# Softmax denominators of the first cross-attention: both head groups summed in one PSUM region, one reciprocal, spread by a VectorE shuffle

A Trainium2 kernel in raw Bass, reviewed for correctness before it was run.

## The reference

~~~python
import numpy as np
import jax
import jax.numpy as jnp
def _softmax(x, axis=-1):
    return jax.nn.softmax(x, axis=axis)
def _gelu(x):
    return jax.nn.gelu(x, approximate=True)
def _silu(x):
    return jax.nn.silu(x)
def _sigmoid(x):
    return jax.nn.sigmoid(x)
def _layernorm(x, axis=-1, eps=1e-05):
    m = jnp.mean(x, axis=axis, keepdims=True)
    v = jnp.var(x, axis=axis, keepdims=True)
    return (x - m) / jnp.sqrt(v + eps)
def _scatter_add(tgt, idx, src, axis=0):
    return tgt.at[idx].add(src)
def _segment_sum(src, seg, n):
    return jax.ops.segment_sum(src, seg, n)
kernel_name = 'mk_xattn_ffn_d2_seqx_r4_950988'
def setup_inputs(seed: int=0):
    np.random.seed(seed)
    _w = jnp.asarray
    def _rec_inputs():
        import jax
        import jax.numpy as jnp
        _rk = jax.random.key(seed)
        x = -0.0003929 + 0.9999 * jax.random.normal(jax.random.fold_in(_rk, 1), (2, 1024, 256), jnp.float32)
        _lenS = 1024 - jax.random.randint(jax.random.fold_in(_rk, 7), (2,), 0, max(1, 1024 // 4) + 1, jnp.int32)
        _lenS2 = 64 - jax.random.randint(jax.random.fold_in(_rk, 8), (2,), 0, max(1, 64 // 4) + 1, jnp.int32)
        _ctx_768P = jax.random.normal(jax.random.fold_in(_rk, 11), (2, 16, 192), jnp.float32)
        _ctx_768c = jax.random.dirichlet(jax.random.fold_in(_rk, 511), 0.3 * jnp.ones((16,), jnp.float32), (2, 64))
        _ctx_768t = jnp.einsum('bsk,bkd->bsd', _ctx_768c, _ctx_768P)
        _ctx_768t = _ctx_768t * jax.lax.rsqrt(jnp.mean(jnp.square(_ctx_768t)) + 1e-12) * 0.953939
        ctx_768 = -0.00055796 + 0.999787 * (_ctx_768t + 0.3 * jax.random.normal(jax.random.fold_in(_rk, 611), (2, 64, 192), jnp.float32))
        return (x, ctx_768)
    x, ctx_768 = _rec_inputs()
    def _L0_xattn_setup():
        import jax, jax.numpy as jnp
        import numpy as np
        IMAGE_DIM = 256
        TEXT_DIM = 192
        NUM_HEADS = 16
        HEAD_DIM = IMAGE_DIM // NUM_HEADS
        key = jax.random.key(seed)
        ks = jax.random.split(key, 14)
        B, N, M = (4, 1024, 128)
        s_img = 1.0 / np.sqrt(IMAGE_DIM)
        s_txt = 1.0 / np.sqrt(TEXT_DIM)
        s_ff = 1.0 / np.sqrt(2 * IMAGE_DIM)
        return {'x': jax.random.normal(ks[0], (B, N, IMAGE_DIM), jnp.float32), 'y': jax.random.normal(ks[1], (B, M, TEXT_DIM), jnp.float32), 'Wq': jax.random.normal(ks[2], (IMAGE_DIM, IMAGE_DIM), jnp.float32) * s_img, 'bq': jax.random.normal(ks[3], (IMAGE_DIM,), jnp.float32) * s_img, 'Wk': jax.random.normal(ks[4], (TEXT_DIM, IMAGE_DIM), jnp.float32) * s_txt, 'bk': jax.random.normal(ks[5], (IMAGE_DIM,), jnp.float32) * s_txt, 'Wv': jax.random.normal(ks[6], (TEXT_DIM, IMAGE_DIM), jnp.float32) * s_txt, 'bv': jax.random.normal(ks[7], (IMAGE_DIM,), jnp.float32) * s_txt, 'W1': jax.random.normal(ks[8], (IMAGE_DIM, 2 * IMAGE_DIM), jnp.float32) * s_img, 'b1': jax.random.normal(ks[9], (2 * IMAGE_DIM,), jnp.float32) * s_img, 'W2': jax.random.normal(ks[10], (2 * IMAGE_DIM, IMAGE_DIM), jnp.float32) * s_ff, 'b2': jax.random.normal(ks[11], (IMAGE_DIM,), jnp.float32) * s_ff}
    _L0_xattn_all = _L0_xattn_setup()
    _L0_xattn_in = {k: v for k, v in _L0_xattn_all.items() if k in ('Wq', 'bq', 'Wk', 'bk', 'Wv', 'bv', 'W1', 'b1', 'W2', 'b2')}
    del _L0_xattn_all
    def _L0_ffn_setup():
        import jax, jax.numpy as jnp
        import numpy as np
        B, S, D_MODEL, D_FF, E, R, TOP_K = (4, 512, 256, 1024, 8, 16, 2)
        key = jax.random.key(seed)
        ks = jax.random.split(key, 9)
        sd = 1.0 / np.sqrt(D_MODEL)
        return {'hidden_states': jax.random.normal(ks[0], (B, S, D_MODEL), jnp.float32), 'wi': jax.random.normal(ks[1], (D_FF, D_MODEL), jnp.float32) * sd, 'bi': jax.random.normal(ks[2], (D_FF,), jnp.float32) * 0.01, 'wo': jax.random.normal(ks[3], (D_MODEL, D_FF), jnp.float32) * (1.0 / np.sqrt(D_FF)), 'bo': jax.random.normal(ks[4], (D_MODEL,), jnp.float32) * 0.01, 'lora_A': jax.random.normal(ks[5], (E, R, D_MODEL), jnp.float32) * sd, 'lora_B': jax.random.normal(ks[6], (E, D_FF, R), jnp.float32) * 0.02, 'gate_w': jax.random.normal(ks[7], (E, D_MODEL), jnp.float32) * sd, 'gate_b': jax.random.normal(ks[8], (E,), jnp.float32) * 0.01}
    _L0_ffn_all = _L0_ffn_setup()
    _L0_ffn_in = {k: v for k, v in _L0_ffn_all.items() if k in ('wi', 'bi', 'wo', 'bo', 'lora_A', 'lora_B', 'gate_w', 'gate_b')}
    del _L0_ffn_all
    def _L1_xattn_setup():
        import jax, jax.numpy as jnp
        import numpy as np
        B, LQ, LK = (4, 512, 512)
        D1, D2, H = (256, 192, 256)
        key = jax.random.key(seed)
        ks = jax.random.split(key, 9)
        s1, s2, sh = (1.0 / np.sqrt(D1), 1.0 / np.sqrt(D2), 1.0 / np.sqrt(H))
        return {'query': jax.random.normal(ks[0], (B, LQ, D1), jnp.float32), 'key': jax.random.normal(ks[1], (B, LK, D2), jnp.float32), 'value': jax.random.normal(ks[2], (B, LK, D2), jnp.float32), 'Wq': jax.random.normal(ks[3], (D1, H), jnp.float32) * s1, 'bq': jax.random.normal(ks[4], (H,), jnp.float32) * s1, 'Wk': jax.random.normal(ks[5], (D2, H), jnp.float32) * s2, 'bk': jax.random.normal(ks[6], (H,), jnp.float32) * s2, 'Wv': jax.random.normal(ks[7], (D2, H), jnp.float32) * s2, 'bv': jax.random.normal(ks[8], (H,), jnp.float32) * s2}
    _L1_xattn_all = _L1_xattn_setup()
    _L1_xattn_in = {k: v for k, v in _L1_xattn_all.items() if k in ('Wq', 'bq', 'Wk', 'bk', 'Wv', 'bv')}
    del _L1_xattn_all
    def _L1_ffn_setup():
        import jax, jax.numpy as jnp
        import numpy as np
        R = 64
        key = jax.random.key(seed)
        k1, k2, k3 = jax.random.split(key, 3)
        B, S, D_IN, D_OUT = (8, 1024, 256, 256)
        x = jax.random.normal(k1, (B, S, D_IN), dtype=jnp.float32)
        weight = jax.random.normal(k2, (D_OUT, D_IN), dtype=jnp.float32) * (1.0 / np.sqrt(D_IN))
        disha = jax.random.normal(k3, (R, D_OUT), dtype=jnp.float32) * 0.01
        return {'x': x, 'weight': weight, 'disha': disha}
    _L1_ffn_all = _L1_ffn_setup()
    _L1_ffn_in = {k: v for k, v in _L1_ffn_all.items() if k in ('weight', 'disha')}
    del _L1_ffn_all
    return {'x': x, 'ctx_768': ctx_768, 'L0_xattn_Wq': _L0_xattn_in['Wq'], 'L0_xattn_bq': _L0_xattn_in['bq'], 'L0_xattn_Wk': _L0_xattn_in['Wk'], 'L0_xattn_bk': _L0_xattn_in['bk'], 'L0_xattn_Wv': _L0_xattn_in['Wv'], 'L0_xattn_bv': _L0_xattn_in['bv'], 'L0_xattn_W1': _L0_xattn_in['W1'], 'L0_xattn_b1': _L0_xattn_in['b1'], 'L0_xattn_W2': _L0_xattn_in['W2'], 'L0_xattn_b2': _L0_xattn_in['b2'], 'L0_ffn_wi': _L0_ffn_in['wi'], 'L0_ffn_bi': _L0_ffn_in['bi'], 'L0_ffn_wo': _L0_ffn_in['wo'], 'L0_ffn_bo': _L0_ffn_in['bo'], 'L0_ffn_lora_A': _L0_ffn_in['lora_A'], 'L0_ffn_lora_B': _L0_ffn_in['lora_B'], 'L0_ffn_gate_w': _L0_ffn_in['gate_w'], 'L0_ffn_gate_b': _L0_ffn_in['gate_b'], 'L1_xattn_Wq': _L1_xattn_in['Wq'], 'L1_xattn_bq': _L1_xattn_in['bq'], 'L1_xattn_Wk': _L1_xattn_in['Wk'], 'L1_xattn_bk': _L1_xattn_in['bk'], 'L1_xattn_Wv': _L1_xattn_in['Wv'], 'L1_xattn_bv': _L1_xattn_in['bv'], 'L1_ffn_weight': _L1_ffn_in['weight'], 'L1_ffn_disha': _L1_ffn_in['disha']}
def reference(x, ctx_768, L0_xattn_Wq, L0_xattn_bq, L0_xattn_Wk, L0_xattn_bk, L0_xattn_Wv, L0_xattn_bv, L0_xattn_W1, L0_xattn_b1, L0_xattn_W2, L0_xattn_b2, L0_ffn_wi, L0_ffn_bi, L0_ffn_wo, L0_ffn_bo, L0_ffn_lora_A, L0_ffn_lora_B, L0_ffn_gate_w, L0_ffn_gate_b, L1_xattn_Wq, L1_xattn_bq, L1_xattn_Wk, L1_xattn_bk, L1_xattn_Wv, L1_xattn_bv, L1_ffn_weight, L1_ffn_disha):
    import jax
    import jax.numpy as jnp
    def _L0_xattn_ref(x, y, Wq, bq, Wk, bk, Wv, bv, W1, b1, W2, b2):
        import jax, jax.numpy as jnp
        import numpy as np
        IMAGE_DIM = 256
        TEXT_DIM = 192
        NUM_HEADS = 16
        HEAD_DIM = IMAGE_DIM // NUM_HEADS
        B, N, _ = x.shape
        M = y.shape[1]
        q = (x @ Wq + bq).reshape(B, N, NUM_HEADS, HEAD_DIM)
        k = (y @ Wk + bk).reshape(B, M, NUM_HEADS, HEAD_DIM)
        v = (y @ Wv + bv).reshape(B, M, NUM_HEADS, HEAD_DIM)
        scale = 1.0 / np.sqrt(HEAD_DIM)
        scores = jnp.einsum('bnhd,bmhd->bhnm', q, k) * scale
        attn = jax.nn.softmax(scores, axis=-1)
        out = jnp.einsum('bhnm,bmhd->bnhd', attn, v).reshape(B, N, IMAGE_DIM)
        h = jax.nn.relu(out @ W1 + b1)
        return h @ W2 + b2
    def _L0_ffn_ref(hidden_states, wi, bi, wo, bo, lora_A, lora_B, gate_w, gate_b):
        import jax, jax.numpy as jnp
        import numpy as np
        B, S, D_MODEL, D_FF, E, R, TOP_K = (4, 512, 256, 1024, 8, 16, 2)
        logits = jnp.einsum('bsd,ed->bse', hidden_states, gate_w) + gate_b
        scores = jax.nn.softmax(logits, axis=-1)
        top_v, top_i = jax.lax.top_k(scores, TOP_K)
        val_sum = top_v.sum(axis=-1)
        out = jnp.zeros_like(hidden_states)
        for e in range(E):
            count = (top_i == e).sum(axis=-1).astype(hidden_states.dtype)
            gate = count * val_sum
            inter = jnp.einsum('bsd,fd->bsf', hidden_states, wi) + bi + jnp.einsum('bsr,fr->bsf', jnp.einsum('bsd,rd->bsr', hidden_states, lora_A[e]), lora_B[e])
            h = jax.nn.relu(inter)
            expert_out = jnp.einsum('bsf,df->bsd', h, wo) + bo
            out = out + gate[..., None] * expert_out
        return out
    def _L1_xattn_ref(query, key, value, Wq, bq, Wk, bk, Wv, bv):
        import jax, jax.numpy as jnp
        import numpy as np
        B, LQ, LK = (4, 512, 512)
        D1, D2, H = (256, 192, 256)
        q = jnp.einsum('bqd,dh->bqh', query, Wq) + bq
        k = jnp.einsum('bkd,dh->bkh', key, Wk) + bk
        v = jnp.einsum('bkd,dh->bkh', value, Wv) + bv
        scores = jnp.einsum('bqh,bkh->bqk', q, k)
        weights = jax.nn.softmax(scores, axis=-1)
        return jnp.einsum('bqk,bkh->bqh', weights, v)
    def _L1_ffn_ref(x, weight, disha):
        import jax, jax.numpy as jnp
        import numpy as np
        R = 64
        result = jnp.einsum('bsd,od->bso', x, weight)
        r = disha.shape[0]
        pooled = x.reshape(*x.shape[:-1], x.shape[-1] // r, r).sum(axis=-2)
        return result + pooled @ disha
    x = x + _L0_xattn_ref(_layernorm(x, axis=-1), ctx_768, L0_xattn_Wq, L0_xattn_bq, L0_xattn_Wk, L0_xattn_bk, L0_xattn_Wv, L0_xattn_bv, L0_xattn_W1, L0_xattn_b1, L0_xattn_W2, L0_xattn_b2)
    x = x + _L0_ffn_ref(_layernorm(x, axis=-1), L0_ffn_wi, L0_ffn_bi, L0_ffn_wo, L0_ffn_bo, L0_ffn_lora_A, L0_ffn_lora_B, L0_ffn_gate_w, L0_ffn_gate_b)
    x = x + _L1_xattn_ref(_layernorm(x, axis=-1), ctx_768, ctx_768, L1_xattn_Wq, L1_xattn_bq, L1_xattn_Wk, L1_xattn_bk, L1_xattn_Wv, L1_xattn_bv)
    x = x + _L1_ffn_ref(_layernorm(x, axis=-1), L1_ffn_weight, L1_ffn_disha)
    return x
_drawn_inputs = setup_inputs
def setup_inputs(seed=0):
    import zlib
    import numpy as np
    out = dict(_drawn_inputs(seed))
    spreads = {}
    factors = {'L0_xattn_bq': 3.462,
     'L0_xattn_bk': 8.0,
     'L0_ffn_bi': 6.053,
     'L0_ffn_bo': 2.822,
     'L0_ffn_gate_b': 7.941,
     'L1_xattn_bk': 8.0}
    for name, (base, spread) in spreads.items():
        noise = np.random.default_rng([zlib.crc32(name.encode()), seed]).standard_normal(out[name].shape)
        drawn = base * np.exp(spread * noise) if base else spread * noise
        out[name] = jnp.asarray(drawn.astype(out[name].dtype))
    for name, factor in factors.items():
        out[name] = (out[name] * factor).astype(out[name].dtype)
    return out
~~~

## The kernel before

This version passed the check below.

Parts that the change does not touch are left out, as marked.

~~~python
import numpy as np
import concourse.bass as bass
import concourse.mybir as mybir
F32 = mybir.dt.float32
F32R = mybir.dt.float32r
U32 = mybir.dt.uint32
ALU = mybir.AluOpType
ACT = mybir.ActivationFunctionType
AX = mybir.AxisListType
P = 128
BATCH, SEQ, D = 2, 1024, 256
KEYS, DC = 64, 192
HEADS = 16
HD = D // HEADS
F1 = 512
DFF, EXPERTS, RANK = 1024, 8, 16
T = 256
NT = T // P
NBLK = BATCH * SEQ // T
TURNED = 3
BPB = SEQ // T
KC = D // P
PAIRS = HEADS // 2
PW = 2 * HD
GPC = P // PW
MXW = 2 * HEADS
CK = DC // 2
NF1 = F1 // P
NFF = DFF // P
GA = EXPERTS * RANK + EXPERTS
SROWS = 3 * PW + HEADS
EPS = 1e-5
SCALE = float(HD) ** -0.5
DPAIRS = PAIRS // 2
NDF = NFF // 2
NDH = NF1 // 2
KV_S = PAIRS * P
HPC = HEADS // KC
KV_B = KC * HPC * KEYS
WIDTHS = {"wq": KC * D, "ga": KC * GA, "w1": KC * F1, "w2": NF1 * D, "lb": DFF, "wi": KC * DFF, "wo": NFF * D}
CHUNKS = {"wq": KC, "ga": KC, "w1": KC, "w2": NF1, "lb": 1, "wi": KC, "wo": NFF}
HIGH_ORDER = ["wq", "w1", "w2", "wi", "ga", "lb", "wo"]
GW = 2 * KEYS + D
SY = KEYS + D
SCORE, LINEAR = (0, D), (KEYS, 0)
FIRST = [("ident", P), ("cols", 20), ("kmask", 8), ("pmask", 2)]
KEPT = [("ones_pair", PW), ("b2row", D), ("gbrow", EXPERTS), ("eid", P)]
VROWS = [("vmask", D), ("bvrow0", D)]
PASSING = [("bvrow1", D), ("wq1t", KC * D)]
BQ, B1, BI, BK0, BK1, BQ1 = 0, 2, 6, 14, 16, 18
def build(nc, io):
    sb = lambda name, shape, dt=F32: nc.alloc_sbuf_tensor(name, [shape[0], int(np.prod(shape[1:]))], dt)
    sems = {}
    def sem(name):
        if name not in sems:
            sems[name] = nc.alloc_semaphore(name)
        return sems[name]
    def r3(t, a, lo=0, hi=None, rows=P):
        v = t[0:rows, lo:hi] if hi is not None else t[0:rows, lo:]
        return v.rearrange("p (a n) -> p a n", a=a)
    def pair(name, a, width):
        return tuple(r3(sb(f"{name}_{hl}", [P, width], F32R), a) for hl in "hl")
    def here():
        return -(-nc.sbuf_base // 32) * 32
    def over(name, shape, dt, offset):
        return nc.alloc_sbuf_tensor_at(name, [shape[0], int(np.prod(shape[1:]))], dt, offset=offset)
    room = here()
    hid_h = sb("hid_h", [P, NFF * T], F32R)
# ... lines 69 to 72 left out
    XTC = pair("xtc", KC, KC * T)
    AT = pair("at", 2, 2 * T)
    ET = pair("et", 1, P)
    ET_END = pair("et_end", 1, P)
# ... lines 77 to 79 left out
    XTF = pair("xtf", KC, KC * T)
    am = sb("am", [P, 3 * T])
    xn2 = sb("xn2", [P, NT * D])
    wh, wl, raw = {}, {}, {}
    for n, width in WIDTHS.items():
        wh[n] = sb(n + "_h", [P, width], F32R)
        at = here()
        wl[n] = sb(n + "_l", [P, width], F32R)
        raw[n] = over("raw_" + n, [P, width], F32, at)
    WH = {n: r3(wh[n], CHUNKS[n]) for n in WIDTHS}
    WL = {n: r3(wl[n], CHUNKS[n]) for n in WIDTHS}
    def views(t, parts):
        out, at = {}, 0
        for n, width in parts:
            out[n] = t[:, at:at + width]
            at += width
        return out
    first = sb("first", [P, sum(n for _, n in FIRST)])
    kept = sb("kept", [P, sum(n for _, n in KEPT)])
    ident, cols, kmask, pmask = (views(first, FIRST)[n] for n, _ in FIRST)
    ones_pair, b2row, gbrow, eid = (views(kept, KEPT)[n] for n, _ in KEPT)
    nbi = sb("nbi", [P, NFF])
    crow = sb("crow", [P, D])
    mhalf = sb("mhalf", [P, NT])
    zeros = sb("zeros", [P, T])
    ks = sb("ks", [SROWS, BATCH * KV_S], F32R)
    KS = r3(ks, BATCH * PAIRS, rows=SROWS)
    kb = sb("kb", [P, BATCH * KV_B], F32R)
    KB = r3(kb, BATCH * KC)
    v0 = sb("v0", [P, BATCH * D])
    gw_h = sb("gw_h", [P, KC * GW], F32R)
    gw_l = sb("gw_l", [P, KC * GW], F32R)
    gw = sb("gw", [P, KC * GW])
    GWR, GWS = r3(gw, KC), (r3(gw_h, KC), r3(gw_l, KC))
    vv_h, vv_l = sb("vv_h", [P, BATCH * 2 * D], F32R), sb("vv_l", [P, BATCH * 2 * D], F32R)
    VV = (r3(vv_h, 2 * BATCH), r3(vv_l, 2 * BATCH))
    v1 = sb("v1", [P, BATCH * D])
    v1t = sb("v1t", [P, BATCH * D])
    late = sb("late", [P, 2 * D])
    avg = sb("avg", [P, 1])
    y = sb("y", [P, NT * SY])
    YS = r3(y, NT)
    YB = [YS[:, :, at:at + D] for at in LINEAR]
# ... lines 123 to 127 left out
    XIN, XMID, XG = r3(xin, NT), r3(xmid, NT), r3(xg, NT)
    XN = {j: r3(t, NT) for j, t in ((1, xn1), (2, xn2))}
    XTA = pair("xta", KC, KC * T)
    XT, Q32 = r3(xn1, KC), r3(qs, KC)
    SCALES = scales[:, :].rearrange("p (n t) -> p t n", t=NT)
    QU = pair("qu", KC, KC * T)
    OA = pair("oa", KC, KC * T)
    hs_h = sb("hs_h", [P, NF1 * T], F32R)
    hs_at = here()
    hs_l = sb("hs_l", [P, NF1 * T], F32R)
    hs32 = over("hs32", [P, NF1 * T], F32, hs_at)
    HS, HS32 = (r3(hs_h, NF1), r3(hs_l, NF1)), r3(hs32, NF1)
    stack = sb("stack", [SROWS, PAIRS * T], F32R)
    QS = r3(stack, PAIRS, rows=SROWS)
    mx = sb("mx", [P, NT * MXW])
    MX = r3(mx, NT)[:, :, 0:HEADS]
    ex = sb("ex", [P, PAIRS * T])
    EX = r3(ex, PAIRS)
    rec, o32 = sb("rec", [P, KC * T]), sb("o32", [P, KC * T])
    REC, O32 = r3(rec, KC), r3(o32, KC)
    lnst = {j: (sb(f"st{j}", [P, NT * 6]), sb(f"mv{j}", [P, NT * 2]), sb(f"ve{j}", [P, NT]), sb(f"nm{j}", [P, NT]),
                sb(f"rs{j}", [P, NT]), sb(f"nmr{j}", [P, NT])) for j in (1, 2, 3, 4)}
    lg, srt, srtd, srte = (sb(n, [P, NT * EXPERTS]) for n in ("lg", "srt", "srtd", "srte"))
    idx = sb("idx", [P, NT * EXPERTS], U32)
    idxf = sb("idxf", [P, NT * EXPERTS])
    gsum, grec, gnum, gate = (sb(n, [P, NT]) for n in ("gsum", "grec", "gnum", "gate"))
    sc1 = sb("sc1", [P, NT * KEYS])
    SC1 = r3(sc1, NT)
    mx1, sum1, rec1 = (sb(n, [P, NT]) for n in ("mx1", "sum1", "rec1"))
    place = [room]
    def temp(name, shape, dt=F32):
        n = int(np.prod(shape[1:]))
        t = over(name, shape, dt, place[0])
        place[0] += -(-4 * n // 32) * 32
        assert place[0] <= room_end, (name, place[0] - room_end)
        return t
    a1 = temp("a1", [CK, 2 * D + 2 * BATCH * KEYS])
    kv0 = temp("kv0", [CK, 2 * D + 2 * BATCH * 2 * KEYS])
    kv1 = temp("kv1", [CK, 2 * 2 * D])
    vrows = temp("vrows", [P, sum(n for _, n in VROWS)])
    vmask, bvrow0 = (views(vrows, VROWS)[n] for n, _ in VROWS)
    passing = temp("passing", [P, sum(n for _, n in PASSING)])
    bvrow1, wq1t = (views(passing, PASSING)[n] for n, _ in PASSING)
    kt0_h, kt0_l = temp("kt0_h", [P, KC * P], F32R), temp("kt0_l", [P, KC * P], F32R)
    kd_h, kd_l = temp("kd_h", [P, BATCH * KC * P], F32R), temp("kd_l", [P, BATCH * KC * P], F32R)
    kt1 = temp("kt1", [P, KC * P])
    CTX, CTXD, WK1, WV1 = 2 * D, 2 * D, 0, 2 * D
    dr_scales = nc.dram_tensor("dr_scales", (T,), F32, kind="Internal").ap()
    dr_kd = [[nc.dram_tensor(f"dr_kd{hl}{b}", (P, KC * P), F32, kind="Internal").ap() for b in range(BATCH)]
             for hl in "hl"]
    psT, psI, psS, psP = (nc.alloc_psum_tensor(n, [P, 1024], F32) for n in ("psT", "psI", "psS", "psP"))
    T_, I_, S_, P_ = (lambda k, t=t: t[:, 512 * k:512 * k + 512] for t in (psT, psI, psS, psP))
    BANKS = (I_(0), I_(1), S_(0), S_(1))
    TURN, SCORES, ETS = (T_(0), S_(0)), (T_(1), S_(1)), (ET, ET_END)
# ... lines 182 to 184 left out
    S = sem
    block = nc.Block()
    with block:
        @block.sync
        def _(sp):
# ... lines 190 to 211 left out
            def stack_q(b, r, groups=range(GPC)):
                half = (0, 1, 0)[r]
                sp.wait_ge(S("ql" if half else "qh"), (b + 1) * KC)
                for g in groups:
                    dst = stack[PW * r:PW * r + PW, :].rearrange("p (m g n) -> p m g n", m=KC, g=GPC)[:, :, g, :]
                    sp.dma_start(as32(dst), as32(QU[half][PW * g:PW * g + PW, :, :])).then_inc(S(f"qstack{r}"), 16)
            def keys_out(hl, b):
                sp.wait_ge(S("kd_h" if hl == 0 else "kd_l"), KC)
                at = slice(b * KC * P, (b + 1) * KC * P)
                sp.dma_start(dr_kd[hl][b], as32((kd_h, kd_l)[hl][:, at])).then_inc(S(f"kd_out{hl}"), 16)
            def keys_in(hl, r, b):
                dst = as32(ks[PW * r:PW * r + PW, b * KV_S:(b + 1) * KV_S])
                sp.dma_start(dst.rearrange("p (m g n) -> p m g n", g=GPC, n=P),
                             dr_kd[hl][b].rearrange("(g p) (m n) -> p m g n", g=GPC, n=P)).then_inc(S(f"ks{b}"), 16)
# ... lines 226 to 228 left out
            sp.dma_start(first[:, :], io["first"]).then_inc(S("ld_first"), 16)
            sp.dma_start(kept[:, :], io["kept"]).then_inc(S("ld_kept"), 16)
            sp.dma_start(kv0[:, :], io["kv0"]).then_inc(S("ld_kv0"), 16)
            sp.dma_start(vrows[:, :], io["vrows"]).then_inc(S("ld_vrows"), 16)
# ... lines 233 to 273 left out
        def _(pe):
            mm = nc.tensor.matmul
            def three(out, lhs, rhs, chunks, passes=range(3), start=True, stop=True, **kw):
                n = len(chunks)
                for q in passes:
                    a, b = ((0, 0), (1, 0), (0, 1))[q]
                    for k, c in enumerate(chunks):
                        last = mm(out, lhs(a, c), rhs(b, c), start=start and q == 0 and k == 0,
                                  stop=stop and q == 2 and k == n - 1, **kw)
                return last
            def passes(parts, chunks, pairs, start, stop):
                for a, b in pairs:
                    for i, (out, lhs, rhs) in enumerate(parts):
                        for k, c in enumerate(chunks):
                            last = mm(out, lhs(a, c), rhs(b, c), start=start and (a, b) == pairs[0] and i == 0 and k == 0,
                                      stop=stop and k == len(chunks) - 1, skip_group_check=True)
                return last
            def w(name, m, n=P):
# ... lines 292 to 303 left out
            def a_queries(b):
# ... lines 305 to 308 left out
                if b == TURNED:
                    pe.wait_ge(S("centred"), 6)
                parts = [(P_(0)[:, m * T:(m + 1) * T], w("wq", m * P), x_of(XTA)) for m in range(KC)]
                pe.wait_ge(S("ln1_h"), b + 1)
                passes(parts, range(KC), ((0, 0), (1, 0)), True, False)
                pe.wait_ge(S("ln1_l"), b + 1)
                passes(parts, range(KC), ((0, 1),), False, True).then_inc(S("q_ps"), 1)
            def a_row_scores(b, t, bank=S_):
                if t == 0:
# ... lines 318 to 324 left out
                for m in range(KC):
                    last = mm(bank(m), QU[0][:, m, t * P:(t + 1) * P], KB[:, b // BPB * KC + m, :], start=True, stop=True)
                last.then_inc(S("row_sc"), 1)
            def a_max_transposes(b):
# ... lines 329 to 331 left out
                if b == 0:
                    pe.wait_ge(S("consts"), 2)
                nc.tensor.transpose(P_(1)[0:NT * MXW, 0:P], mx[:, :], ident).then_inc(S("mxT_ps"), 1)
            def a_scores(b, d):
                if d == 0:
# ... lines 337 to 340 left out
                        pe.wait_ge(S(f"qstack{r}"), (b + 1) * 16 * GPC)
                    pe.wait_ge(S("mstack"), (b + 1) * NT)
                if d >= 2:
                    pe.wait_ge(S("ex"), b * DPAIRS + d - 1)
                for k in range(2):
                    last = mm(S_(d % 2)[:, k * T:(k + 1) * T], KS[:, b // BPB * PAIRS + 2 * d + k, :],
                              QS[:, 2 * d + k, :], start=True, stop=True)
                last.then_inc(S("sc"), 1)
            def a_attend(b, m):
                if m == 0 and b % BPB == 0:
                    pe.wait_ge(S("v0_ready"), b // BPB + 1)
                    pe.wait_ge(S("ld_kept"), 16)
                at = b // BPB * D
                for d in (2 * m, 2 * m + 1):
                    pe.wait_ge(S("ex"), b * DPAIRS + d + 1)
                    for c in (2 * d, 2 * d + 1):
                        rows = slice(PW * (c % GPC), PW * (c % GPC) + PW)
                        mm(P_(m)[rows, 0:T], v0[:, at + c * PW:at + (c + 1) * PW], EX[:, c, :], start=True, stop=True)
                        last = mm(P_(m)[rows, T:2 * T], ones_pair, EX[:, c, :], start=True, stop=True)
                last.then_inc(S("pv"), 1)
            def a_hidden(b, u):
                if u == 0:
                    if b == 0:
                        pe.wait_ge(S("lo_w"), 2)
                    pe.wait_ge(S("oh"), (b + 1) * KC)
                parts = [(S_(u)[:, k * T:(k + 1) * T], w("w1", (2 * u + k) * P), x_of(OA)) for k in range(2)]
                passes(parts, range(KC), ((0, 0), (1, 0)), True, False)
                if u == 0:
                    pe.wait_ge(S("ol"), (b + 1) * KC)
                passes(parts, range(KC), ((0, 1),), False, True).then_inc(S("hs_ps"), 1)
            def a_out(b, half):
                if b == 0 and half == 0:
                    pe.wait_ge(S("lo_wp"), 1)
                parts = [(P_(1)[:, t * D:(t + 1) * D], x_of(HS, t * P, P), w("w2", 0, D)) for t in range(NT)]
                pe.wait_ge(S("hsh"), b * NDH + half + 1)
                passes(parts, range(2 * half, 2 * half + 2), ((0, 0), (0, 1)), half == 0, False)
                if half == 0:
                    return
                pe.wait_ge(S("hsl"), (b + 1) * NDH)
                passes(parts, range(NF1), ((1, 0),), False, True).then_inc(S("x1_ps"), 1)
            def f_gate(b, h):
                if b == 0:
                    pe.wait_ge(S("lo_w"), 4)
                if h is not None:
                    pe.wait_ge(S("ql"), (h + 1) * KC)
                parts = [(P_(0)[:, t * 256:t * 256 + GA], x_of(XTF, t * P, P), w("ga", 0, GA)) for t in range(NT)]
                pe.wait_ge(S("ln2_h"), b + 1)
                passes(parts, range(KC), ((0, 0), (0, 1)), True, False)
                pe.wait_ge(S("ln2_l"), b + 1)
                passes(parts, range(KC), ((1, 0),), False, True).then_inc(S("ga_ps"), 1)
            def f_lora_transposes(b):
                pe.wait_ge(S("am"), b + 1)
                for k in range(2 * NT):
                    last = nc.tensor.transpose(P_(0)[:, k * P:(k + 1) * P], am[:, k * P:(k + 1) * P], ident)
                last.then_inc(S("amT"), 1)
            def f_base(b, u, bank=None):
# ... lines 397 to 406 left out
                for k in range(2):
                    three(bank[:, k * T:(k + 1) * T], w("wi", (2 * u + k) * P), x_of(XTF), range(KC),
                          start=k == 0, stop=False, skip_group_check=True)
            def f_lora(b, u, which, signal, bank=None):
                bank = I_(u % 2) if bank is None else bank
                for k in range(2):
                    f = 2 * u + k
                    for q, (x, y) in enumerate(((0, 0), (1, 0), (0, 1))):
                        last = mm(bank[:, k * T:(k + 1) * T], (WH, WL)[x]["lb"][:, 0, f * P:(f + 1) * P],
                                  AT[y][:, which, :], start=False, stop=q == 2, skip_group_check=True)
                last.then_inc(S(signal), 1)
            def f_first(b, u, bank=None):
# ... lines 419 to 423 left out
            def f_second(b, u, bank=None):
                pe.wait_ge(S("r1"), b * NDF + u + 1)
                f_lora(b, u, 1, "second_ps", bank)
            def f_out(b, t, high=True, low=True):
                if t == 0:
                    if b == 0:
# ... lines 430 to 434 left out
                if low:
                    pe.wait_ge(S("hidl"), (b + 1) * NDF)
                    last = passes(part, range(NFF), ((1, 0),), False, True)
                    if t == NT - 1:
                        last.then_inc(S("x2_ps"), 1)
# ... lines 440 to 460 left out
            def c_attend(b):
# ... lines 462 to 465 left out
                for t in range(NT):
                    rows = slice(t * KEYS, (t + 1) * KEYS)
                    for q, (x, y_) in enumerate(((0, 0), (1, 0), (0, 1))):
                        last = mm(T_(t), ET[x][rows, 0, :], VV[y_][rows, at:at + 2, :], start=q == 0, stop=q == 2)
                last.then_inc(S("p1"), 1)
            def fold_turn():
# ... lines 472 to 478 left out
            def fold_means():
                pe.wait_ge(S("consts"), 1)
                pe.wait_ge(S("wc_sum"), 1)
                for c in range(KC):
                    last = mm(T_(1)[:, 0:GW], avg[:, 0:1].broadcast_to([P, P]), GWR[:, c, :], start=c == 0,
                              stop=c == KC - 1)
                last.then_inc(S("gw_mean"), 1)
            def fold_values():
                pe.wait_ge(S("v1t"), 1)
                pe.wait_ge(S("gw"), 1)
                for b in range(BATCH):
                    for c in range(KC):
                        last = mm(T_(0)[:, b * D:(b + 1) * D], v1t[:, (b * KC + c) * P:(b * KC + c + 1) * P],
                                  GWR[:, c, KEYS:KEYS + D], start=c == 0, stop=c == KC - 1)
                last.then_inc(S("vw_ps"), 1)
            def query_means():
                pe.wait_ge(S("consts"), 1)
                parts = [as32(t["wq"][:, c * D:(c + 1) * D]) for t in (wh, wl) for c in range(KC)]
                for n, part in enumerate(parts):
                    last = mm(I_(1)[:, 0:D], avg[:, 0:1].broadcast_to([P, P]), part, start=n == 0,
                              stop=n == len(parts) - 1)
                last.then_inc(S("centred"), 1)
# ... lines 501 to 607 left out
            def body(a, f, c, h):
                A_, F_, C_, H_ = (v is not None for v in (a, f, c, h))
# ... lines 610 to 736 left out
        def _(act):
            A = nc.scalar.activation
# ... lines 739 to 769 left out
            def exps(b, d):
                act.wait_ge(S("sc"), b * DPAIRS + d + 1)
                A(EX[:, 2 * d:2 * d + 2, :], S_(d % 2).rearrange("p (k n) -> p k n", k=2), ACT.Exp,
                  scale=SCALE).then_inc(S("ex"), 1)
            def attended(b, m):
                act.wait_ge(S("o32"), b * KC + m + 1)
                A(OA[0][:, m, :], O32[:, m, :], ACT.Identity).then_inc(S("oh"), 1)
# ... lines 777 to 788 left out
            def lora_high(b):
                act.wait_ge(S("amT"), b + 1)
                A(AT[0], P_(0).rearrange("p (c n) -> p c n", c=2), ACT.Identity).then_inc(S("ath"), 1)
            def first_relu(b, u, bank=None):
                bank = I_(u % 2) if bank is None else bank
# ... lines 794 to 820 left out
            def stack_q(half, r, g):
                dst = stack[PW * r:PW * r + PW, :].rearrange("p (m g n) -> p m g n", m=KC, g=GPC)[:, :, g, :]
                act.dma_start(as32(dst), as32(QU[half][PW * g:PW * g + PW, :, :])).then_inc(S(f"qstack{r}"), 16)
            def high_weights(n):
                act.wait_ge(S("ld_" + n), 16)
# ... lines 826 to 863 left out
            def body(a, f, c, h):
                A_, F_, C_, H_ = (v is not None for v in (a, f, c, h))
# ... lines 866 to 876 left out
                if C_:
# ... lines 878 to 888 left out
                    weights_high(c)
                    attended(a, 0)
                    sum_high(f, 1)
                    first_relu(f, 2)
                else:
# ... lines 894 to 901 left out
                    if F_:
                        sum_high(f, 1)
                    attended(a, 0)
                    if F_:
                        first_relu(f, 2)
                if A_:
                    attended(a, 1)
                if F_:
                    first_relu(f, 3)
# ... lines 911 to 986 left out
        def _(dve):
            V = nc.vector
            SUB, ADD, MULT, MAX = ALU.subtract, ALU.add, ALU.mult, ALU.max
# ... lines 990 to 1009 left out
            def queries_scaled(b):
                n = b - TURNED
                dve.wait_ge(S("q_ps"), b + 1)
                dve.wait_ge(S("scales_in"), (n + 1) * 16)
                for m in range(KC):
                    V.tensor_tensor(Q32[:, m, :].rearrange("p (t n) -> p t n", t=NT),
                                    P_(0)[:, m * T:(m + 1) * T].rearrange("p (t n) -> p t n", t=NT), SCALES,
                                    MULT).then_inc(S("q32"), 1)
            def centred_low():
                dve.wait_ge(S("centred"), 5)
                V.tensor_tensor(wl["wq"][:, :], qs[:, :], as32(wh["wq"][:, :]), SUB).then_inc(S("centred"), 1)
            def queries_low(b):
                dve.wait_ge(S("qh"), (b + 1) * KC)
                for m in range(KC):
                    V.scalar_tensor_tensor(out=QU[1][:, m, :],
                                           in0=P_(0)[:, m * T:(m + 1) * T] if b < TURNED else Q32[:, m, :],
                                           scalar=cols[:, BQ + m:BQ + m + 1], in1=as32(QU[0][:, m, :]),
                                           op0=ADD, op1=SUB).then_inc(S("ql"), 1)
            def row_max(b, t, ps=psS):
                dve.wait_ge(S("row_sc"), b * NT + t + 1)
                V.reduce_max(MX[:, t, :], ps[:, :].rearrange("p (h k) -> p h k", h=HEADS), AX.X).then_inc(S("mx"), 1)
            def attended(b, m):
                dve.wait_ge(S("pv"), b * KC + m + 1)
                V.reciprocal(REC[:, m, :], P_(m)[:, T:2 * T]).then_inc(S("rec"), 1)
                dve.wait_ge(S("rec"), b * KC + m + 1)
                V.tensor_tensor(O32[:, m, :], P_(m)[:, 0:T], REC[:, m, :], MULT).then_inc(S("o32"), 1)
            def first_residual(b):
                dve.wait_ge(S("x1_ps"), b + 1)
                dve.wait_ge(S("xres"), b + 1)
                if b > 0:
                    dve.wait_ge(S("xg"), b)
                V.tensor_tensor(xmid[:, :], P_(1), xr[:, :], ADD).then_inc(S("x1"), 1)
            def experts(b):
                lg3, srt3, idx3, idxf3 = (r3(t, NT) for t in (lg, srt, idx, idxf))
                ga3 = P_(0).rearrange("p (t n) -> p t n", t=NT)
                dve.wait_ge(S("ga_ps"), b + 1)
                V.tensor_tensor(lg3, ga3[:, :, EXPERTS * RANK:GA], gbrow.unsqueeze(1).broadcast_to([P, NT, EXPERTS]),
                                ADD).then_inc(S("lg"), 1)
                dve.wait_ge(S("lg"), b + 1)
                V.tensor_copy(gnum[:, :], lg3[:, :, 0])
                for t in range(NT):
                    V.max(srt3[:, t, :], lg3[:, t, :]).then_inc(S("srt"), 1)
                dve.wait_ge(S("srt"), (b + 1) * NT)
                V.tensor_tensor(r3(srtd, NT), srt3, srt3[:, :, 0:1].broadcast_to([P, NT, EXPERTS]), SUB).then_inc(
                    S("srtd"), 1)
                for t in range(NT):
# ... lines 1056 to 1059 left out
                for q, at in ((0, 0), (1, 2 * T)):
                    for t in range(NT):
                        V.scalar_tensor_tensor(out=am[:, at + t * P:at + (t + 1) * P], in0=eid,
                                               scalar=idxf3[:, t, q:q + 1], in1=ga3[:, t, 0:P],
                                               op0=ALU.is_equal, op1=MULT).then_inc(S("masked"), 1)
                dve.wait_ge(S("masked"), (b + 1) * 2 * NT)
                V.tensor_tensor(am[:, T:2 * T], am[:, 2 * T:3 * T], am[:, 0:T], SUB).then_inc(S("am"), 1)
            def gates(b):
# ... lines 1068 to 1071 left out
                dve.wait_ge(S("gsum"), (b + 1) * 2)
                V.reciprocal(grec[:, :], gsum[:, :]).then_inc(S("grec"), 1)
                dve.wait_ge(S("grec"), b + 1)
                V.tensor_tensor(gate[:, :], gnum[:, :], grec[:, :], MULT).then_inc(S("gate"), 1)
            def lora_low(b):
                dve.wait_ge(S("ath"), b + 1)
                V.tensor_tensor(AT[1], P_(0).rearrange("p (c n) -> p c n", c=2), as32(AT[0]), SUB).then_inc(S("atl"), 1)
            def hidden_sum(b, u, bank=None):
                bank = I_(u % 2) if bank is None else bank
# ... lines 1081 to 1092 left out
            def weights_shift(b):
# ... lines 1094 to 1100 left out
                dve.wait_ge(S("sc1b"), (b + 1) * NT)
                V.reduce_max(mx1[:, :], SC1, AX.X, negate=True).then_inc(S("mx1"), 1)
            def weights_sums(b):
                dve.wait_ge(S("ex1"), b + 1)
                V.reduce_sum(sum1[:, :], SC1, AX.X).then_inc(S("sum1"), 1)
                dve.wait_ge(S("sum1"), b + 1)
                V.reciprocal(rec1[:, :], sum1[:, :]).then_inc(S("rec1"), 1)
            def weights_low(b):
                dve.wait_ge(S("eh"), b + 1)
# ... lines 1110 to 1153 left out
            def end(b):
                def residual(t):
                    dve.wait_ge(S("x2_ps"), b + t + 1)
                    V.scalar_tensor_tensor(out=X2[:, t, :], in0=P_(t)[:, 0:D], scalar=gate[:, t:t + 1],
                                           in1=XG[:, t, :], op0=MULT, op1=ADD).then_inc(S("x2"), 1)
                def statistics(t):
# ... lines 1160 to 1169 left out
                for t in range(NT):
# ... lines 1171 to 1175 left out
                    dve.wait_ge(S("sc1b"), b * NT + t + 1)
                    V.reduce_max(mx1[:, t:t + 1], SC1[:, t, :], AX.X, negate=True).then_inc(S("mx1"), 1)
                for t in range(NT):
                    dve.wait_ge(S("ex1"), b + t + 1)
                    V.reduce_sum(sum1[:, t:t + 1], SC1[:, t, :], AX.X).then_inc(S("sum1"), 1)
                    dve.wait_ge(S("sum1"), b + t + 1)
                    V.reciprocal(rec1[:, t:t + 1], sum1[:, t:t + 1]).then_inc(S("rec1"), 1)
                    dve.wait_ge(S("eh"), b + t + 1)
                    V.tensor_tensor(ETS[t][1][0:KEYS, 0, :], TURN[t][0:KEYS, 0:P], as32(ETS[t][0][0:KEYS, 0, :]),
                                    SUB).then_inc(S("el"), 1)
                for t in range(NT):
                    dve.wait_ge(S("p1"), b + t + 1)
                    dve.wait_ge(S("rec1"), b + t + 1)
                    V.scalar_tensor_tensor(out=X3[:, t, :], in0=P_(t)[:, 0:D], scalar=rec1[:, t:t + 1],
                                           in1=X2[:, t, :], op0=MULT, op1=ADD).then_inc(S("x3"), 1)
                    dve.wait_ge(S("x3"), b * NT + t + 1)
                    tile_stats(4, b, t, X3)
                    V.scalar_tensor_tensor(out=YB[b // BPB][:, t, :], in0=P_(t)[:, D:2 * D], scalar=rec1[:, t:t + 1],
                                           in1=YB[b // BPB][:, t, :], op0=MULT, op1=ADD).then_inc(S("z"), 1)
                dve.wait_ge(S("stored"), b * 16)
                for t in range(NT):
                    dve.wait_ge(S("ln4_rs"), b + t + 1)
                    dve.wait_ge(S("z"), b * NT + t + 1)
                    V.scalar_tensor_tensor(out=X4[:, t, :], in0=YB[b // BPB][:, t, :], scalar=lnst[4][4][:, t:t + 1],
                                           in1=X3[:, t, :], op0=MULT, op1=ADD).then_inc(S("x4"), 1)
            def body(a, f, c, h):
                A_, F_, C_, H_ = (v is not None for v in (a, f, c, h))
                if F_:
                    lora_low(f)
                if C_:
                    weights_shift(c)
                if H_:
                    dve.wait_ge(S("x_in"), (h + 1) * 16)
                    norm_stats(1, h, XIN)
                if C_:
                    hidden_sum(f, 0)
                    attended(a, 0)
                    hidden_sum(f, 1)
                    weights_low(c)
                    attended(a, 1)
                    weights_sums(c)
                    third_residual(c)
                    scaled_linear(c)
                else:
                    if F_:
                        hidden_sum(f, 0)
                        hidden_sum(f, 1)
                    attended(a, 0)
                    attended(a, 1)
                if f == 0:
                    dve.wait_ge(S("gw_mean"), 1)
                    V.tensor_tensor(GWR, GWR, T_(1)[:, 0:GW].unsqueeze(1).broadcast_to([P, KC, GW]), SUB).then_inc(
                        S("gw"), 1)
                if F_:
                    hidden_sum(f, 2)
                if f == 0:
                    dve.wait_ge(S("vv_h"), 1)
                    V.tensor_tensor(VV[1][:, 0:2 * BATCH:2, :], r3(v1, BATCH), as32(VV[0][:, 0:2 * BATCH:2, :]),
                                    SUB).then_inc(S("vv_l"), 1)
                if C_:
                    dve.wait_ge(S("x3"), (c + 1) * NT)
                    norm_stats(4, c, X3)
                if H_ and h < TURNED:
                    low(1, h, XTA, T_(1))
                if f == 0:
                    dve.wait_ge(S("gw_h"), 1)
# ... lines 1242 to 1351 left out
        def _(pool):
            G_ = nc.gpsimd
# ... lines 1354 to 1383 left out
            def residual(b):
                if b > 0:
                    pool.wait_ge(S("x1"), b)
                pool.wait_ge(S("x_in"), (b + 1) * 16)
                G_.tensor_tensor(r3(xr, NT), XIN, b2row.unsqueeze(1).broadcast_to([P, NT, D]), ALU.add).then_inc(
                    S("xres"), 1)
            def query_weights():
# ... lines 1391 to 1416 left out
            def body(a, f, c, h):
                A_, F_, C_, H_ = (v is not None for v in (a, f, c, h))
# ... lines 1419 to 1466 left out
            def indicators(b):
                pool.wait_ge(S("ld_first"), 16)
                G_.tensor_scalar(ks[3 * PW:SROWS, b * KV_S:(b + 1) * KV_S].rearrange("p (h k) -> p h k", h=HEADS),
                                 ident[0:HEADS, 0:HEADS].unsqueeze(2).broadcast_to([HEADS, HEADS, KEYS]), -1.0, None,
                                 ALU.mult).then_inc(S("ks_ind"), 1)
# ... lines 1472 to 1488 left out
IN = ["x", "xt", "a1", "first", "kept", "wq", "kv0", "vrows", "kv1", "passing", "w1", "w2", "ga", "lb", "late", "wi", "wo",
      "wc"]
def kernel(x, ctx_768, **w):
    import concourse.bacc as bacc
    from concourse.bass_utils import run_bass_kernel_spmd
    def rows(a):
        a = np.asarray(a)
        return a.reshape(-1, P, a.shape[1]).transpose(1, 0, 2).reshape(P, -1)
    def crows(a):
        a = np.asarray(a)
        return a.reshape(2, CK, a.shape[1]).transpose(1, 0, 2).reshape(CK, -1)
    def col(v):
        return np.asarray(v).reshape(-1, P).T
    def every(v):
        return np.broadcast_to(np.asarray(v)[None, :], (P, v.shape[0]))
    p, c = np.arange(P), np.arange(D)
    small = {
        "kmask": (p[:, None] // HD == np.arange(8)[None, :]).astype(np.float32),
        "pmask": (p[:, None] // HD % 2 == np.arange(2)[None, :]).astype(np.float32),
        "ident": np.eye(P, dtype=np.float32),
        "vmask": (p[:, None] // KEYS == (c[None, :] // HD) % 2).astype(np.float32),
        "ones_pair": (p[:, None] // KEYS == np.arange(PW)[None, :] // HD).astype(np.float32),
        "eid": np.broadcast_to((p // RANK).astype(np.float32)[None, :], (P, P)),
        "cols": np.concatenate([col(w[n]) for n in ("L0_xattn_bq", "L0_xattn_b1", "L0_ffn_bi", "L0_xattn_bk",
                                                    "L1_xattn_bk", "L1_xattn_bq")], axis=1),
        "b2row": every(w["L0_xattn_b2"]), "gbrow": every(w["L0_ffn_gate_b"]),
        "bvrow0": every(w["L0_xattn_bv"]), "bvrow1": every(w["L1_xattn_bv"]),
        "wq1t": rows(np.asarray(w["L1_xattn_Wq"]).T),
    }
    side = lambda parts: np.concatenate(parts, axis=1)
    ct = np.asarray(ctx_768).reshape(BATCH * KEYS, DC).T.reshape(2, CK, BATCH, KEYS).transpose(1, 0, 2, 3)
    arrays = {
        "x": np.asarray(x).reshape(BATCH * SEQ, D),
        "xt": np.asarray(x).reshape(NBLK, P, NT, KC, P).transpose(0, 4, 3, 2, 1).reshape(NBLK * P, KC * T),
        "a1": side([crows(w["L0_xattn_Wk"]), ct.reshape(CK, -1)]),
        "kv0": side([crows(w["L0_xattn_Wv"]), np.concatenate([ct, ct], axis=3).reshape(CK, -1)]),
        "kv1": side([crows(w["L1_xattn_Wk"]), crows(w["L1_xattn_Wv"])]),
        "vrows": side([small[n] for n, _ in VROWS]),
        "first": side([small[n] for n, _ in FIRST]),
        "kept": side([small[n] for n, _ in KEPT]),
        "passing": side([small[n] for n, _ in PASSING]),
        "late": side([every(w["L0_ffn_bo"]), np.concatenate([np.asarray(w["L1_ffn_disha"])] * 2, axis=0)]),
        "wq": rows(w["L0_xattn_Wq"]), "w1": rows(w["L0_xattn_W1"]), "w2": rows(w["L0_xattn_W2"]),
        "ga": rows(np.concatenate([np.asarray(w["L0_ffn_lora_A"]).reshape(EXPERTS * RANK, D),
                                   np.asarray(w["L0_ffn_gate_w"])], axis=0).T),
        "lb": np.asarray(w["L0_ffn_lora_B"]).transpose(0, 2, 1).reshape(EXPERTS * RANK, DFF),
        "wi": rows(np.asarray(w["L0_ffn_wi"]).T), "wo": rows(np.asarray(w["L0_ffn_wo"]).T),
        "wc": rows(np.asarray(w["L1_ffn_weight"]).T),
    }
    nc = bacc.Bacc("TRN2", target_bir_lowering=False, num_devices=1)
    io, feeds = {}, {}
    for n in IN:
        feeds[f"in_{n}"] = np.ascontiguousarray(arrays[n])
        io[n] = nc.dram_tensor(f"in_{n}", feeds[f"in_{n}"].shape, F32, kind="ExternalInput").ap()
    io["out"] = nc.dram_tensor("out", (BATCH * SEQ, D), F32, kind="ExternalOutput").ap()
# ... lines 1544 to 1547 left out
~~~

## The change

The change halves the reciprocal work of the first attention. The key sums of all sixteen heads go into one [128, T] half of `P_(1)`: each 32-row strip holds four heads on eight lanes each, selected by the new `ones_lanes` weights, and the two head groups accumulate into it. VectorE takes one reciprocal of that region (`inverses`). A `stream_shuffle` per group then copies the right lane to each head's sixteen rows before the numerators are multiplied.

~~~diff
--- before.py
+++ after.py
@@ -43,9 +43,10 @@
 GW = 2 * KEYS + D
 SY = KEYS + D
 SCORE, LINEAR = (0, D), (KEYS, 0)
 FIRST = [("ident", P), ("cols", 20), ("kmask", 8), ("pmask", 2)]
-KEPT = [("ones_pair", PW), ("b2row", D), ("gbrow", EXPERTS), ("eid", P)]
+LANES = 8
+KEPT = [("ones_lanes", KC * PW), ("b2row", D), ("gbrow", EXPERTS), ("eid", P)]
 VROWS = [("vmask", D), ("bvrow0", D)]
 PASSING = [("bvrow1", D), ("wq1t", KC * D)]
 BQ, B1, BI, BK0, BK1, BQ1 = 0, 2, 6, 14, 16, 18
 def build(nc, io):
@@ -96,9 +97,9 @@
         return out
     first = sb("first", [P, sum(n for _, n in FIRST)])
     kept = sb("kept", [P, sum(n for _, n in KEPT)])
     ident, cols, kmask, pmask = (views(first, FIRST)[n] for n, _ in FIRST)
-    ones_pair, b2row, gbrow, eid = (views(kept, KEPT)[n] for n, _ in KEPT)
+    ones_lanes, b2row, gbrow, eid = (views(kept, KEPT)[n] for n, _ in KEPT)
     nbi = sb("nbi", [P, NFF])
     crow = sb("crow", [P, D])
     mhalf = sb("mhalf", [P, NT])
     zeros = sb("zeros", [P, T])
@@ -144,8 +145,9 @@
     ex = sb("ex", [P, PAIRS * T])
     EX = r3(ex, PAIRS)
     rec, o32 = sb("rec", [P, KC * T]), sb("o32", [P, KC * T])
     REC, O32 = r3(rec, KC), r3(o32, KC)
+    INV = REC[:, 1, :]
     lnst = {j: (sb(f"st{j}", [P, NT * 6]), sb(f"mv{j}", [P, NT * 2]), sb(f"ve{j}", [P, NT]), sb(f"nm{j}", [P, NT]),
                 sb(f"rs{j}", [P, NT]), sb(f"nmr{j}", [P, NT])) for j in (1, 2, 3, 4)}
     lg, srt, srtd, srte = (sb(n, [P, NT * EXPERTS]) for n in ("lg", "srt", "srtd", "srte"))
     idx = sb("idx", [P, NT * EXPERTS], U32)
@@ -355,10 +357,12 @@
                     pe.wait_ge(S("ex"), b * DPAIRS + d + 1)
                     for c in (2 * d, 2 * d + 1):
                         rows = slice(PW * (c % GPC), PW * (c % GPC) + PW)
                         mm(P_(m)[rows, 0:T], v0[:, at + c * PW:at + (c + 1) * PW], EX[:, c, :], start=True, stop=True)
-                        last = mm(P_(m)[rows, T:2 * T], ones_pair, EX[:, c, :], start=True, stop=True)
-                last.then_inc(S("pv"), 1)
+                        last = mm(P_(1)[rows, T:2 * T], ones_lanes[:, m * PW:(m + 1) * PW], EX[:, c, :], start=m == 0,
+                                  stop=m == 1, skip_group_check=True)
+                if m == 1:
+                    last.then_inc(S("pv"), 1)
             def a_hidden(b, u):
                 if u == 0:
                     if b == 0:
                         pe.wait_ge(S("lo_w"), 2)
@@ -1027,12 +1031,17 @@
                                            op0=ADD, op1=SUB).then_inc(S("ql"), 1)
             def row_max(b, t, ps=psS):
                 dve.wait_ge(S("row_sc"), b * NT + t + 1)
                 V.reduce_max(MX[:, t, :], ps[:, :].rearrange("p (h k) -> p h k", h=HEADS), AX.X).then_inc(S("mx"), 1)
+            def inverses(b):
+                dve.wait_ge(S("pv"), b + 1)
+                V.reciprocal(INV, P_(1)[:, T:2 * T]).then_inc(S("rec"), 1)
             def attended(b, m):
-                dve.wait_ge(S("pv"), b * KC + m + 1)
-                V.reciprocal(REC[:, m, :], P_(m)[:, T:2 * T]).then_inc(S("rec"), 1)
-                dve.wait_ge(S("rec"), b * KC + m + 1)
+                if m == 0:
+                    dve.wait_ge(S("rec"), b * 3 + 1)
+                even, odd = LANES * m, HD + LANES * m
+                V.stream_shuffle(REC[:, m, :], INV, [even] * HD + [odd] * HD).then_inc(S("rec"), 1)
+                dve.wait_ge(S("rec"), b * 3 + 2 + m)
                 V.tensor_tensor(O32[:, m, :], P_(m)[:, 0:T], REC[:, m, :], MULT).then_inc(S("o32"), 1)
             def first_residual(b):
                 dve.wait_ge(S("x1_ps"), b + 1)
                 dve.wait_ge(S("xres"), b + 1)
@@ -1208,19 +1217,21 @@
                     dve.wait_ge(S("x_in"), (h + 1) * 16)
                     norm_stats(1, h, XIN)
                 if C_:
                     hidden_sum(f, 0)
-                    attended(a, 0)
+                    inverses(a)
                     hidden_sum(f, 1)
                     weights_low(c)
+                    attended(a, 0)
                     attended(a, 1)
                     weights_sums(c)
                     third_residual(c)
                     scaled_linear(c)
                 else:
                     if F_:
                         hidden_sum(f, 0)
                         hidden_sum(f, 1)
+                    inverses(a)
                     attended(a, 0)
                     attended(a, 1)
                 if f == 0:
                     dve.wait_ge(S("gw_mean"), 1)
@@ -1506,9 +1517,10 @@
         "kmask": (p[:, None] // HD == np.arange(8)[None, :]).astype(np.float32),
         "pmask": (p[:, None] // HD % 2 == np.arange(2)[None, :]).astype(np.float32),
         "ident": np.eye(P, dtype=np.float32),
         "vmask": (p[:, None] // KEYS == (c[None, :] // HD) % 2).astype(np.float32),
-        "ones_pair": (p[:, None] // KEYS == np.arange(PW)[None, :] // HD).astype(np.float32),
+        "ones_lanes": (2 * (p[:, None] // KEYS) + np.arange(KC * PW)[None, :] // PW
+                       == np.arange(KC * PW)[None, :] % PW // LANES).astype(np.float32),
         "eid": np.broadcast_to((p // RANK).astype(np.float32)[None, :], (P, P)),
         "cols": np.concatenate([col(w[n]) for n in ("L0_xattn_bq", "L0_xattn_b1", "L0_ffn_bi", "L0_xattn_bk",
                                                     "L1_xattn_bk", "L1_xattn_bq")], axis=1),
         "b2row": every(w["L0_xattn_b2"]), "gbrow": every(w["L0_ffn_gate_b"]),
~~~

## The check

The check is the build for the chip, then a run in the instruction-level simulator with its race detector on. The run must end, and the outputs must be finite and agree with the reference within bounds. The ways it can end:

A. it passes
B. a data race: two accesses to the same memory (SBUF, PSUM or DRAM) that nothing orders, a PSUM bank conflict among them
C. a semaphore race: a wait that different increments can meet, or an increment or clear that is not ordered with a wait and can change what the wait sees
D. deadlock or hang: instructions wait on each other for ever, whether the build finds the cycle, the simulator stops, or the run times out
E. NaN or inf turns up in an output or on the way
F. wrong values: finite, but they differ from the reference by more than the check allows
G. a read of memory that was never written or still holds another tile's data, or an access out of bounds
H. the build refuses the kernel: no space, an operand or instruction that the hardware rules do not allow, or a check of the builder such as low-precision accumulation
I. the chip stops the program with an error

## The review, before the run

**Weights and layout.** For group `m`, `ones_lanes` is one where `2*(p//64) + m == j//8`. Group 0 fills lanes 0-7 (even head) and 16-23 (odd head) of each strip; group 1 fills lanes 8-15 and 24-31. Every other column is exactly zero. The shuffle masks, 0/16 for `m=0` and 8/24 for `m=1`, match this. `KEPT` and the host array both grow to 64 columns. Safe.

**PSUM accumulation, the least trusted place.** The scheme needs group 1's ones matmul to add to what group 0 left in `P_(1)[rows, T:2T]`: `start=m == 0, stop=m == 1, skip_group_check=True`. The numerator matmul in the same loop is `mm(P_(m)[rows, 0:T], ..., start=True, stop=True)`. For `m=1` that is also bank `P_(1)`, with the same `rows`.

Trace strip 0:
1. `m=0`, `c=0`: the numerator goes to `P_(0)`. The ones matmul, with start, writes `P_(1)[0:32, 256:512]` and sets the written-bits of those columns. Lanes 0-7 and 16-23 hold sums; the rest hold 0.
2. `m=1`, `c=4`: the numerator writes `P_(1)[0:32, 0:256]` with `start=True`. The Trainium skill's PSUM page says a start clears the bits of the whole 2 KiB bank on every quadrant written, not only of the addressed columns. Columns 256:512 lose their bits; their data stays.
3. `m=1`, `c=4`: the ones matmul has `start=False` and finds clear bits, so it overwrites. Lanes 8-15 and 24-31 get sums, while lanes 0-7 and 16-23 get its zero products.

The same happens in strips 1 to 3 with `c=5..7`. `skip_group_check=True` silences a check but does not alter the bits.

The old code relies on this bank-wide clear. `passes` starts only at `i == 0`, so in `a_out` the second half of `P_(1)` never gets its own start, although earlier matmuls have set its bits. That version passed, so the simulator must clear the whole bank.

**Consequence.** `V.reciprocal(INV, P_(1)[:, T:2 * T])` meets exact zeros on half of the lanes and gives inf. The `m=0` shuffle copies lanes 0 and 16, both inf, over every row of `REC[:, 0, :]`. `O32[:, 0, :]` becomes inf or NaN in block 0 and flows into `OA` and on.

**Semaphores.** `pv` now rises once per block and `inverses` waits for `b + 1`. `rec` rises three times per block (reciprocal, two shuffles), against waits `b*3+1`, `b*3+2`, `b*3+3`. Consistent in the shown code; a hidden waiter on either would matter.

**Reuse of REC.** `INV` is `REC[:, 1, :]`. The `m=0` shuffle reads it and is waited for before the `m=1` shuffle overwrites it in place. Safe.

**PSUM reuse.** `P_(1)` is now written one step earlier, in `a_attend(b, 0)`. Its earlier content, the transposed maxima, is presumably consumed before `mstack`, on which `a_scores` waits. `a_out` overwrites `P_(1)` only after `oh`, then `hsh`, hence after both `o32` products. Safe as shown.

**Order of engines.** VectorE now needs both attend groups before `hidden_sum(f, 1)`. No `exps` follows ACT's `attended(a, 0)` in the shown tail, so ACT does not obviously close a cycle. PE's body is hidden, which leaves a small chance of deadlock.

**Build.** The mask has 32 entries, and SBUF grows by 128 bytes per partition.

A 2%, B 2%, C 1%, D 3%, E 83%, F 3%, G 1%, H 4%, I 1%.
Forecast: E

## The result

The version produced NaN or inf.

~~~text
NonfiniteError: rec has 16384 nonfinite elements, 50%
~~~

## The repair

A later version passed the same check. Against the failing version:

~~~diff
--- before.py
+++ after.py
@@ -351,19 +351,20 @@
             def a_attend(b, m):
                 if m == 0 and b % BPB == 0:
                     pe.wait_ge(S("v0_ready"), b // BPB + 1)
                     pe.wait_ge(S("ld_kept"), 16)
                 at = b // BPB * D
                 for d in (2 * m, 2 * m + 1):
                     pe.wait_ge(S("ex"), b * DPAIRS + d + 1)
                     for c in (2 * d, 2 * d + 1):
                         rows = slice(PW * (c % GPC), PW * (c % GPC) + PW)
-                        mm(P_(m)[rows, 0:T], v0[:, at + c * PW:at + (c + 1) * PW], EX[:, c, :], start=True, stop=True)
+                        mm(P_(m)[rows, 0:T], v0[:, at + c * PW:at + (c + 1) * PW], EX[:, c, :], start=m == 0, stop=True,
+                           skip_group_check=True)
                         last = mm(P_(1)[rows, T:2 * T], ones_lanes[:, m * PW:(m + 1) * PW], EX[:, c, :], start=m == 0,
                                   stop=m == 1, skip_group_check=True)
                 if m == 1:
                     last.then_inc(S("pv"), 1)
             def a_hidden(b, u):
                 if u == 0:
                     if b == 0:
                         pe.wait_ge(S("lo_w"), 2)
                     pe.wait_ge(S("oh"), (b + 1) * KC)
~~~

## Why

**The fault.** In `a_attend`, the group-1 numerator matmul and the shared denominators lie in the same PSUM bank. The numerator goes to `P_(m)[rows, 0:T]` with `start=True`. For `m == 1` that is `P_(1)`, whose other half, `P_(1)[rows, T:2 * T]`, now holds a sum that is still open between the two groups.

The old code had no open sum there. Each group wrote its ones product into its own `P_(m)[rows, T:2*T]` with `start=True, stop=True`, so nothing had to survive a later start. The change made the ones product accumulate (`start=m == 0, stop=m == 1`) but left the numerator's `start=True` beside it.

**The order of events in one 32-row strip.** Take rows 0 to 31.
1. With `m=0`, `c=0`, the ones matmul starts. It writes sums on lanes 0-7 and 16-23 and exact zeros on lanes 8-15 and 24-31, because those columns of `ones_lanes` are zero. The written-bits of columns T to 2T are set.
2. With `m=1`, `c=4`, the numerator matmul starts in columns 0 to T of the same bank and quadrant. The Trainium skill's PSUM page states that a start clears the bits, not the data, of the whole 2 KiB bank on the quadrants written. The denominator columns lose their bits.
3. With `m=1`, `c=4`, the ones matmul has `start=False`, finds clear bits and overwrites. Lanes 8-15 and 24-31 get sums. Lanes 0-7 and 16-23 get the zero products of group 1's weights.

The other three strips go the same way with `c=5` to `c=7`.

**The message.** `V.reciprocal(INV, P_(1)[:, T:2 * T])` writes 128 × 256 = 32768 elements. Sixteen lanes of every strip hold zero, 64 lanes in all, and 64 × 256 = 16384, which is the count and the 50% in the message. It also places the nonfinite values in the reciprocal's output, not in a shuffle's. The first shuffle would copy lanes 0 and 16, both inf, to all rows and give 100%.

**The repair.** The line that cures it is `start=m == 0` on the numerator. For `m=1` the numerator no longer clears the bank, so the denominator bits set in step 1 stay set and the ones matmul adds.

The numerator itself still comes out right without a start. The group-0 ones matmul cleared the bank on that quadrant and set bits only in columns T to 2T. Columns 0 to T are therefore clear and the numerator overwrites old contents. Both groups visit each of the four strips exactly once, since `c % GPC` runs 0 to 3 in each. For `m=0` the numerator is in `P_(0)` and keeps its start as before.

The added `skip_group_check=True` changes no bits, so alone it should not remove the fault; that was not run. The ones matmul already carried that flag when it failed. Whether the check would refuse the repaired numerator without it is not run. The weights, the shuffle masks and the semaphore counts were left alone, and the later version passed with them.

**What is not settled.** The count alone does not say which half of the lanes was zero. A lost group 1 would also give 50%. The bit rule and the changed start flag in the repair point to the group-0 lanes.

## On a chip

It would do harm on a chip: the Trainium skill's PSUM page gives the bank-wide clear as measured on trn2 and says that a group whose bits another group's start clears gets wrong numbers and no error. Half of the denominators would be lost, and no error would say so; a check of the results would be needed. What the chip's reciprocal returns for zero is not shown.

## The review in hindsight

The forecast was right in letter and in cause. The deciding step was the trace of `m=1`, `c=4`: "the numerator writes `P_(1)[0:32, 0:256]` with `start=True`", followed by the bank-wide clear and an overwrite by the ones matmul. It also predicted zeros "on half of the lanes", which is the 50% in the message.

Two supports made it firm. `ones_lanes` has exact zeros in the other group's columns, so the overwrite leaves 0 and not a wrong finite sum. The use of one start per bank in `passes`, by code that had passed, showed that the simulator clears the whole bank.

The review followed the inf on into `O32`; the run stopped earlier, over nonfinite values in the reciprocal's own output. The chance it kept for a refusal by the build did not come about.

## What to carry to other kernels

When a PSUM sum is changed to stay open across other matmuls, list every matmul and transpose that writes the same 2 KiB bank and the same 32-partition quadrants until the sum closes, and look at each start flag (a PE transpose of 1- or 2-byte elements clears the bits whatever its flag). Disjoint columns give no protection, because a start clears the written-bits of the whole bank on those quadrants. One idiom is to give the start, in each quadrant, to the first matmul issued there only; a later group must then use columns that no matmul has written in that quadrant since that start, where it overwrites without one. A flag that skips the group check does not change what the bits do.
